# Rescheduling the front, tail and quantise jobs across the sixteen units of each pipelined attention slot

A Trainium2 kernel in raw Bass, reviewed for correctness before it was run.

## The reference

~~~python
import numpy as np
import jax
import jax.numpy as jnp
def _softmax(x, axis=-1):
    return jax.nn.softmax(x, axis=axis)
def _gelu(x):
    return jax.nn.gelu(x, approximate=True)
def _silu(x):
    return jax.nn.silu(x)
def _sigmoid(x):
    return jax.nn.sigmoid(x)
def _layernorm(x, axis=-1, eps=1e-05):
    m = jnp.mean(x, axis=axis, keepdims=True)
    v = jnp.var(x, axis=axis, keepdims=True)
    return (x - m) / jnp.sqrt(v + eps)
def _scatter_add(tgt, idx, src, axis=0):
    return tgt.at[idx].add(src)
def _segment_sum(src, seg, n):
    return jax.ops.segment_sum(src, seg, n)
kernel_name = 'mk_xattn_ffn_d1_seqx_r4_8eb517'
def setup_inputs(seed: int=0):
    np.random.seed(seed)
    _w = jnp.asarray
    def _rec_inputs():
        import jax
        import jax.numpy as jnp
        _rk = jax.random.key(seed)
        x = 7.22e-05 + 1 * jax.random.normal(jax.random.fold_in(_rk, 1), (16, 256, 256), jnp.float32)
        _lenS = 256 - jax.random.randint(jax.random.fold_in(_rk, 7), (16,), 0, max(1, 256 // 4) + 1, jnp.int32)
        _lenS2 = 256 - jax.random.randint(jax.random.fold_in(_rk, 8), (16,), 0, max(1, 256 // 4) + 1, jnp.int32)
        _ctx_1024P = jax.random.normal(jax.random.fold_in(_rk, 11), (16, 16, 256), jnp.float32)
        _ctx_1024c = jax.random.dirichlet(jax.random.fold_in(_rk, 511), 0.3 * jnp.ones((16,), jnp.float32), (16, 256))
        _ctx_1024t = jnp.einsum('bsk,bkd->bsd', _ctx_1024c, _ctx_1024P)
        _ctx_1024t = _ctx_1024t * jax.lax.rsqrt(jnp.mean(jnp.square(_ctx_1024t)) + 1e-12) * 0.953939
        ctx_1024 = 4.13588e-05 + 0.999923 * (_ctx_1024t + 0.3 * jax.random.normal(jax.random.fold_in(_rk, 611), (16, 256, 256), jnp.float32))
        return (x, ctx_1024)
    x, ctx_1024 = _rec_inputs()
    def _L0_xattn_setup():
        import jax, jax.numpy as jnp
        import numpy as np
        HEADS = 8
        DIM_HEAD = 64
        key = jax.random.key(seed)
        ks = jax.random.split(key, 9)
        B, N1, N2, D = (4, 512, 512, 256)
        inner = HEADS * DIM_HEAD
        s_in = 1.0 / np.sqrt(D)
        s_inner = 1.0 / np.sqrt(inner)
        return {'x1': jax.random.normal(ks[0], (B, N1, D), jnp.float32), 'x2': jax.random.normal(ks[1], (B, N2, D), jnp.float32), 'Wq1': jax.random.normal(ks[2], (D, inner), jnp.float32) * s_in, 'Wk1': jax.random.normal(ks[3], (D, inner), jnp.float32) * s_in, 'Wv1': jax.random.normal(ks[4], (D, inner), jnp.float32) * s_in, 'Wk2': jax.random.normal(ks[5], (D, inner), jnp.float32) * s_in, 'Wv2': jax.random.normal(ks[6], (D, inner), jnp.float32) * s_in, 'Wo': jax.random.normal(ks[7], (inner, D), jnp.float32) * s_inner, 'bo': jnp.zeros((D,), jnp.float32)}
    _L0_xattn_all = _L0_xattn_setup()
    _L0_xattn_in = {k: v for k, v in _L0_xattn_all.items() if k in ('Wq1', 'Wk1', 'Wv1', 'Wk2', 'Wv2', 'Wo', 'bo')}
    del _L0_xattn_all
    def _L0_ffn_setup():
        import jax, jax.numpy as jnp
        import numpy as np
        D_MODEL = 256
        EXPERT_DIM = 512
        N_EXPERTS = 8
        LN_EPS = 1e-05
        def _bit_quant(W):
            scale = jnp.clip(jnp.mean(jnp.abs(W), axis=-1, keepdims=True), 1e-05, None)
            w_q = jnp.clip(jnp.round(W / scale), -1.0, 1.0) * scale
            return W + jax.lax.stop_gradient(w_q - W)
        key = jax.random.key(seed)
        ks = jax.random.split(key, 7)
        x = jax.random.normal(ks[0], (4, 512, D_MODEL), dtype=jnp.float32)
        shared_w1 = jax.random.normal(ks[1], (EXPERT_DIM, D_MODEL), dtype=jnp.float32) / np.sqrt(EXPERT_DIM)
        shared_w2 = jax.random.normal(ks[2], (D_MODEL, EXPERT_DIM), dtype=jnp.float32) / np.sqrt(D_MODEL)
        expert_w1 = jax.random.normal(ks[3], (N_EXPERTS, EXPERT_DIM, D_MODEL), dtype=jnp.float32) / np.sqrt(EXPERT_DIM)
        expert_w2 = jax.random.normal(ks[4], (N_EXPERTS, D_MODEL, EXPERT_DIM), dtype=jnp.float32) / np.sqrt(D_MODEL)
        router_w = 0.02 * jax.random.normal(ks[5], (N_EXPERTS, D_MODEL), dtype=jnp.float32)
        ln_gamma = jnp.ones((D_MODEL,), dtype=jnp.float32)
        ln_beta = jnp.zeros((D_MODEL,), dtype=jnp.float32)
        return {'x': x, 'shared_w1': shared_w1, 'shared_w2': shared_w2, 'expert_w1': expert_w1, 'expert_w2': expert_w2, 'router_w': router_w, 'ln_gamma': ln_gamma, 'ln_beta': ln_beta}
    _L0_ffn_all = _L0_ffn_setup()
    _L0_ffn_in = {k: v for k, v in _L0_ffn_all.items() if k in ('shared_w1', 'shared_w2', 'expert_w1', 'expert_w2', 'router_w', 'ln_gamma', 'ln_beta')}
    del _L0_ffn_all
    return {'x': x, 'ctx_1024': ctx_1024, 'L0_xattn_Wq1': _L0_xattn_in['Wq1'], 'L0_xattn_Wk1': _L0_xattn_in['Wk1'], 'L0_xattn_Wv1': _L0_xattn_in['Wv1'], 'L0_xattn_Wk2': _L0_xattn_in['Wk2'], 'L0_xattn_Wv2': _L0_xattn_in['Wv2'], 'L0_xattn_Wo': _L0_xattn_in['Wo'], 'L0_xattn_bo': _L0_xattn_in['bo'], 'L0_ffn_shared_w1': _L0_ffn_in['shared_w1'], 'L0_ffn_shared_w2': _L0_ffn_in['shared_w2'], 'L0_ffn_expert_w1': _L0_ffn_in['expert_w1'], 'L0_ffn_expert_w2': _L0_ffn_in['expert_w2'], 'L0_ffn_router_w': _L0_ffn_in['router_w'], 'L0_ffn_ln_gamma': _L0_ffn_in['ln_gamma'], 'L0_ffn_ln_beta': _L0_ffn_in['ln_beta']}
def reference(x, ctx_1024, L0_xattn_Wq1, L0_xattn_Wk1, L0_xattn_Wv1, L0_xattn_Wk2, L0_xattn_Wv2, L0_xattn_Wo, L0_xattn_bo, L0_ffn_shared_w1, L0_ffn_shared_w2, L0_ffn_expert_w1, L0_ffn_expert_w2, L0_ffn_router_w, L0_ffn_ln_gamma, L0_ffn_ln_beta):
    import jax
    import jax.numpy as jnp
    def _L0_xattn_ref(x1, x2, Wq1, Wk1, Wv1, Wk2, Wv2, Wo, bo):
        import jax, jax.numpy as jnp
        import numpy as np
        HEADS = 8
        DIM_HEAD = 64
        h, d = (HEADS, DIM_HEAD)
        scale = d ** (-0.5)
        B, N1, _ = x1.shape
        N2 = x2.shape[1]
        def split_heads(t, n):
            return t.reshape(B, n, h, d)
        q1 = split_heads(x1 @ Wq1, N1)
        k1 = split_heads(x1 @ Wk1, N1)
        v1 = split_heads(x1 @ Wv1, N1)
        k2 = split_heads(x2 @ Wk2, N2)
        v2 = split_heads(x2 @ Wv2, N2)
        k = jnp.concatenate([k1, k2], axis=1)
        v = jnp.concatenate([v1, v2], axis=1)
        sim = jnp.einsum('bihd,bjhd->bhij', q1.astype(jnp.float32), k.astype(jnp.float32)) * scale
        attn = jax.nn.softmax(sim, axis=-1)
        out = jnp.einsum('bhij,bjhd->bihd', attn, v)
        out = out.reshape(B, N1, h * d)
        return out @ Wo + bo
    def _L0_ffn_ref(x, shared_w1, shared_w2, expert_w1, expert_w2, router_w, ln_gamma, ln_beta):
        import jax, jax.numpy as jnp
        import numpy as np
        D_MODEL = 256
        EXPERT_DIM = 512
        N_EXPERTS = 8
        LN_EPS = 1e-05
        def _bit_quant(W):
            scale = jnp.clip(jnp.mean(jnp.abs(W), axis=-1, keepdims=True), 1e-05, None)
            w_q = jnp.clip(jnp.round(W / scale), -1.0, 1.0) * scale
            return W + jax.lax.stop_gradient(w_q - W)
        mu = jnp.mean(x, axis=-1, keepdims=True)
        var = jnp.mean(jnp.square(x - mu), axis=-1, keepdims=True)
        h = (x - mu) / jnp.sqrt(var + LN_EPS) * ln_gamma + ln_beta
        sw1, sw2 = (_bit_quant(shared_w1), _bit_quant(shared_w2))
        shared_out = jax.nn.silu(jnp.einsum('btd,fd->btf', h, sw1)) @ sw2.T
        probs = jax.nn.softmax(h @ router_w.T, axis=-1)
        top_prob = jnp.max(probs, axis=-1)
        top_idx = jnp.argmax(probs, axis=-1)
        ew1, ew2 = (_bit_quant(expert_w1), _bit_quant(expert_w2))
        h1 = jax.nn.silu(jnp.einsum('btd,efd->ebtf', h, ew1))
        eo = jnp.einsum('ebtf,edf->ebtd', h1, ew2)
        gate = jax.nn.one_hot(top_idx, N_EXPERTS, dtype=h.dtype) * top_prob[..., None]
        routed_out = jnp.einsum('ebtd,bte->btd', eo, gate)
        return shared_out + routed_out
    x = x + _L0_xattn_ref(_layernorm(x, axis=-1), ctx_1024, L0_xattn_Wq1, L0_xattn_Wk1, L0_xattn_Wv1, L0_xattn_Wk2, L0_xattn_Wv2, L0_xattn_Wo, L0_xattn_bo)
    x = x + _L0_ffn_ref(_layernorm(x, axis=-1), L0_ffn_shared_w1, L0_ffn_shared_w2, L0_ffn_expert_w1, L0_ffn_expert_w2, L0_ffn_router_w, L0_ffn_ln_gamma, L0_ffn_ln_beta)
    return x
_drawn_inputs = setup_inputs
def setup_inputs(seed=0):
    import zlib
    import numpy as np
    out = dict(_drawn_inputs(seed))
    spreads = {'L0_xattn_bo': (0.0, 0.1), 'L0_ffn_ln_gamma': (1.0, 0.2), 'L0_ffn_ln_beta': (0.0, 0.296)}
    factors = {}
    for name, (base, spread) in spreads.items():
        noise = np.random.default_rng([zlib.crc32(name.encode()), seed]).standard_normal(out[name].shape)
        drawn = base * np.exp(spread * noise) if base else spread * noise
        out[name] = jnp.asarray(drawn.astype(out[name].dtype))
    for name, factor in factors.items():
        out[name] = (out[name] * factor).astype(out[name].dtype)
    return out
~~~

## The kernel before

This version passed the check below.

Parts that the change does not touch are left out, as marked.

~~~python
from contextlib import ExitStack
import concourse.bass as bass
from concourse import mybir
F32 = mybir.dt.float32
F16 = mybir.dt.float16
F32R = mybir.dt.float32r
I32 = mybir.dt.int32
U32 = mybir.dt.uint32
ALU = mybir.AluOpType
ACT = mybir.ActivationFunctionType
AX = mybir.AxisListType
P = 128
B, T, D = 16, 256, 256
HEADS, DH = 8, 64
INNER = HEADS * DH
KEYS = 2 * T
DC = D // P
IC = INNER // P
TB = T // P
KB = KEYS // P
UNITS = TB * HEADS
VW = DH + 1
E, FW = 8, 512
FC = FW // P
EPS = 1e-5
QSCALE = DH ** -0.5
HSCALE = 16.0
RSCALE = 64.0
TILES = B * TB
SLOTS = TILES + E
RING = 4
ABSENT = 8192
FC_CTX, V2, V3, FC_X, Q0, Q1, K0, K1, K2, K3, V0, V1, QUANT = range(13)
FRONT_AT = {0: FC_CTX, 2: V2, 3: V3, 4: FC_X, 5: Q0, 6: Q1, 7: K0, 8: K1, 9: K2, 10: K3, 11: V0, 12: V1, 15: QUANT}
FRONT = 13
SPLIT = 12
OT0, WO0, OT1, WO1, HT, ROUTER, UP0, UP1, DOWN = range(9)
TAIL_AT = {1: OT0, 3: WO0, 4: OT1, 6: WO1, 9: HT, 10: ROUTER, 11: UP0, 12: UP1, 15: DOWN}
TAIL = 9
SHARED_Q = 2
PREP = 3
def xattn_ffn(nc, x, ctx_in, wq1, wk1, wv1, wk2, wv2, wo, bo, sw1, sw2, ew1, ew2, router_w, gamma, beta, out):
    rows = nc.dram_tensor("rows", [B * T, 2 * D], F32, kind="Internal").ap()
    with ExitStack() as ctx:
        def sb(name, shape, dt):
            return ctx.enter_context(nc.sbuf_tensor(name, shape, dt))
        def bank(name):
            return ctx.enter_context(nc.psum_tensor(name, [P, 512], F32))
        def sem(name):
            return ctx.enter_context(nc.semaphore(name))
        ident = sb("ident", [P, P], F32)
        ident16 = sb("ident16", [P, P], F16)
        ones = sb("ones", [P, P], F32)
        below16 = sb("below16", [P, P], F16)
        ones16 = sb("ones16", [P, P], F16)
        minus_half = sb("minus_half", [P, TB], F32)
        WQ, WK1, WV1, WK2, WV2 = range(5)
        w_hi = sb("w_hi", [P, 5, DC, INNER], F32R)
        w_lo = sb("w_lo", [P, 5, DC, INNER], F32R)
# ... lines 60 to 115 left out
        S = [bank("S0"), bank("S1")]
        PT = [bank("PT0"), bank("PT1")]
        O = [bank("O0"), bank("O1")]
        FB = bank("FB")
        TBK = bank("TBK")
# ... lines 121 to 210 left out
        block = ctx.enter_context(nc.Block())
        def at_least(eng, s, value):
            if isinstance(value, int) and value <= 0:
                return
            eng.wait_ge(s, value)
        def slots(eng, body):
# ... lines 217 to 221 left out
            for b in range(B - 2, B + 1):
                body(b, b % 2, (b + 1) // 2)
        def is_static(b):
            return isinstance(b, int)
        def has_front(b):
            return not is_static(b) or b + 1 < B
        def has_attention(b):
            return not is_static(b) or 0 <= b < B
        def has_tail(b):
            return not is_static(b) or b >= 1
        def units_of(b):
# ... lines 233 to 304 left out
        def _(sp):
# ... lines 306 to 316 left out
            sp.dma_start(xb[:, :, :], x_v[0]).then_inc(xr_loaded, 16)
            sp.wait_ge(tern_ready, 1)
            sp.dma_start(raw_down, sw2.rearrange("(c p) f -> p c f", p=P)).then_inc(raw_loaded, 16)
            sp.wait_ge(prep_full, 1)
            sp.dma_start(small[0:1, :], bo.rearrange("(a n) -> a n", a=1)).then_inc(small_in, 16)
            def body(b, par, e):
                f, t, fp = b + 1, b - 1, 1 - par
                if has_front(b):
                    at_least(sp, tern_ready, f + SHARED_Q)
                    src = (ew1_v if fp == 0 else ew2_v)[bass.ds(e, 1)].rearrange("e p c d -> p (e c) d")
                    sp.dma_start(raw_up if fp == 0 else raw_down, src).then_inc(raw_loaded, 16)
                    if not is_static(b) or f + 1 < B:
                        nb = bass.ds(f + 1, 1)
                        sp.wait_ge(f_full, f * FRONT + SHARED_Q + FC_CTX + 1)
                        sp.dma_start(c_in[:, :, :], c_v[nb].rearrange("b p t d -> p (b t) d")).then_inc(c_loaded, 16)
                        sp.wait_ge(x1_ready, f + 1)
                        sp.dma_start(x_in[:, :, :], x_v[nb].rearrange("b p t d -> p (b t) d")).then_inc(x_loaded, 16)
                    for s in range(2):
                        sp.wait_ge(f_lo, f * SPLIT + Q0 + s + 1)
                        for odd in range(2):
                            for half in range(2):
                                sp.dma_start(q_st[fp][half * DH:(half + 1) * DH, 4 * s + odd:4 * s + odd + 3:2, :, :],
                                             q_stage[s][odd * DH:(odd + 1) * DH, :, :, :]).then_inc(q_stacked[s], 16)
                    for c in range(IC):
                        sp.wait_ge(f_lo, f * SPLIT + K0 + c + 1)
                        for odd in range(2):
                            for half in range(2):
# ... lines 344 to 356 left out
        def _(pool):
# ... lines 358 to 370 left out
            for i in range(2):
                g.memset(v_st[i][:, 0, :, :, DH:VW], 1.0).then_inc(const_ready, 1)
                g.memset(v_st[i][:, 1, :, :, DH:VW], 0.0).then_inc(const_ready, 1)
            def body(b, par, e):
                f, t = b + 1, b - 1
                if has_front(b):
                    pool.wait_ge(ve1_ready, f + 1)
                    g.tensor_tensor(rs1[:, :], ve1[:, :], minus_half[:, :], ALU.pow).then_inc(rs1_ready, 1)
                if has_tail(b):
# ... lines 380 to 386 left out
                    pool.wait_ge(h_hi_ready, t + 1)
                    g.tensor_tensor(ht_lo[:, :, :], ht[:, :, :], ht_hi[:, :, :], ALU.subtract).then_inc(h_lo_ready, 1)
                    for j in range(2):
                        pool.wait_ge(gate_ready, t * 2 + j + 1)
# ... lines 391 to 393 left out
                        g.tensor_tensor(g_lo[:, 2 * j:2 * j + 2, :], gate[j][:, :, :], g_hi[:, 2 * j:2 * j + 2, :],
                                        ALU.subtract).then_inc(g_lo_ready, 1)
                    pool.wait_ge(shared_ready, t + 1)
                    g.tensor_tensor(row[:, :, 0:D], row[:, :, 0:D], x2[:, :, :], ALU.add).then_inc(r_ready, 1)
            slots(pool, body)
            pool.wait_ge(rows_stored, 16 * B)
            g.iota(iota_lane, [[1, P]], base=0, channel_multiplier=0,
                   allow_small_or_imprecise_dtypes=True).then_inc(iota_ready, 1)
            g.iota(iota_tile, [[1, SLOTS]], base=0, channel_multiplier=0,
                   allow_small_or_imprecise_dtypes=True).then_inc(iota_ready, 1)
            g.iota(iota_tiles128, [[P, TILES]], base=0, channel_multiplier=0,
                   allow_small_or_imprecise_dtypes=True).then_inc(iota_ready, 1)
            g.iota(iota_tile1, [[1, TILES]], base=1, channel_multiplier=0,
                   allow_small_or_imprecise_dtypes=True).then_inc(iota_ready, 1)
            g.iota(iota_down, [[-1, E]], base=E, channel_multiplier=0,
                   allow_small_or_imprecise_dtypes=True).then_inc(iota_ready, 1)
            g.iota(iota_p, [[1, 1]], base=0, channel_multiplier=1,
                   allow_small_or_imprecise_dtypes=True).then_inc(iota_ready, 1)
            g.memset(ones32, 1.0).then_inc(iota_ready, 1)
            g.memset(row[:, :, :], 0.0).then_inc(zeroed, 1)
            pool.wait_ge(zeroed, 1)
            pool.wait_ge(table_ready, 1)
            def gather(a):
                if a >= RING:
                    pool.wait_ge(e_out, a - RING + 1)
                g.indirect_dma_start(out=g_rows[a % RING], out_offset=None, in_=rows,
                                     in_offset=bass.IndirectOffsetOnAxis(ap=slot_idx[:, a:a + 1], axis=0),
                                     bounds_check=B * T - 1, oob_is_err=False).then_inc(gathered[a % RING], 16)
            for a in range(RING):
                gather(a)
            for a in range(SLOTS):
# ... lines 425 to 429 left out
                g.indirect_dma_start(out=out, out_offset=bass.IndirectOffsetOnAxis(ap=slot_idx[:, a:a + 1], axis=0),
                                     in_=e_res[a % 2], in_offset=None,
                                     bounds_check=B * T - 1, oob_is_err=False).then_inc(stored[a % 2], 16)
                if a + RING < SLOTS:
                    gather(a + RING)
# ... lines 435 to 437 left out
        def _(act):
            a_ = nc.scalar.activation
            for n in range(5):
                act.wait_ge(weights_in, 16 * 6)
                a_(w_hi[:, n, :, :], landing[n].rearrange("p (c n) -> p c n", c=DC), ACT.Copy,
                   scale=QSCALE if n == WQ else 1.0).then_inc(w_hi_ready, 1)
            a_(wo_hi[:, :, :], landing[5].rearrange("p (c n) -> p c n", c=IC), ACT.Copy).then_inc(w_hi_ready, 1)
            def ternary_move(n, e, down):
                act.wait_ge(f_full, n[0])
                if down:
                    dst = down16[:, bass.ds(e, 1), :, :].rearrange("p a c d -> p (a c d)")
                else:
                    dst = up16[:, bass.ds(e, 1), :, :].rearrange("p a c f -> p (a c f)")
                a_(dst, fb16, ACT.Copy).then_inc(tern_moved, 1)
            ternary_move((1,), E, False)
            act.wait_ge(prep_full, 1)
            tbr = TBK[:, 0:DC * E].rearrange("p (c e) -> p c e", c=DC)
            a_(rw_hi[:, :, :], tbr, ACT.Copy, scale=RSCALE).then_inc(rw_hi_ready, 1)
            ternary_move((2,), E, True)
            act.wait_ge(prep_full, 2)
            a_(bo_row[:, :], TBK[:, 0:D], ACT.Copy).then_inc(prep_free, 1)
            act.wait_ge(prep_full, 3)
            a_(shared_row[:, :], TBK[:, 0:D], ACT.Copy).then_inc(prep_free, 1)
            act.wait_ge(gb_in, 32)
            act.wait_ge(half_up_ready, 1)
            def front_hi(b, par, e, j):
                f, fp = b + 1, 1 - par
                if j == QUANT:
                    ternary_move((f * FRONT + SHARED_Q + QUANT + 1,),
                                 e, fp == 1)
                    return
                act.wait_ge(f_full, f * FRONT + SHARED_Q + j + 1)
                if j in (FC_CTX, FC_X):
                    lo = T if j == FC_CTX else 0
                    a_(xt_hi[:, :, lo:lo + T], fb2, ACT.Copy).then_inc(f_hi, 1)
                elif j in (V0, V1, V2, V3):
                    jb = {V0: 0, V1: 1, V2: 2, V3: 3}[j]
                    a_(v_st[fp][:, 0, jb, :, 0:DH], fb_heads, ACT.Copy).then_inc(f_hi, 1)
                elif j in (Q0, Q1):
                    at_least(act, q_stacked[j - Q0], f * 64)
                    a_(q_stage[j - Q0][:, :, 0, :], fb2, ACT.Copy).then_inc(f_hi, 1)
                else:
                    c = j - K0
                    at_least(act, k_stacked[c % 2], f * 128 + 64 * (c // 2))
                    a_(k_stage[c % 2][:, 0, :], FB[:, :], ACT.Copy).then_inc(f_hi, 1)
            def tail_act(b, j):
                t = b - 1
                if j in (OT0, OT1):
                    act.wait_ge(t_full, t * TAIL + j + 1)
                    a_(ot_hi[:, :, :], TBK[:, :].rearrange("p (c t) -> p c t", c=IC), ACT.Copy)\
                        .then_inc(ot_hi_ready, 1)
                elif j == HT:
                    act.wait_ge(t_full, t * TAIL + j + 1)
                    for c in range(DC):
                        last = a_(ht[:, c, :], tb2[:, c, :], ACT.Identity, bias=gb[:, 1, c:c + 1], scale=gb[:, 0, c:c + 1])
                    last.then_inc(ht_ready, 1)
                    act.wait_ge(ht_ready, t + 1)
                    a_(ht_hi[:, :, :], ht[:, :, :], ACT.Copy).then_inc(h_hi_ready, 1)
                elif j == ROUTER:
                    act.wait_ge(t_full, t * TAIL + j + 1)
                    a_(logits[:, bass.ds(t * TB, TB), :], TBK[:, 0:TB * E].rearrange("p (t e) -> p t e", e=E),
                       ACT.Copy).then_inc(logits_ready, 1)
                elif j in (UP0, UP1):
                    act.wait_ge(t_full, t * TAIL + j + 1)
                    for c in range(2):
                        n = 2 * (j - UP0) + c
                        last = a_(th[:, c, :], tb2[:, c, :], ACT.Tanh, scale=half_up[:, n:n + 1])
                    last.then_inc(th_ready, 1)
            def body(b, par, e):
                for u in units_of(b):
                    g = b * UNITS + u
                    if has_attention(b):
                        act.wait_ge(max_ready, g + 1)
                        if not (is_static(b) and b == 0 and u < 2):
                            act.wait_ge(pt_ready, g - 1)
                        a_(probs[u % 2][:, :], S[u % 2][:, :], ACT.Exp, bias=neg_max[:, u % 4:u % 4 + 1])\
                            .then_inc(probs_ready, 1)
                    if (has_attention(b) and not (is_static(b) and b == 0 and u == 0)) or (is_static(b) and b == B and u == 0):
                        act.wait_ge(pt_ready, g)
                        if not (is_static(b) and b == 0 and u < 3):
                            act.wait_ge(pv_done, g - 2)
                        a_(pt_hi[(u + 1) % 2][:, :, :], PT[(u + 1) % 2][:, :].rearrange("p (k i) -> p k i", k=KB),
                           ACT.Copy).then_inc(pt_hi_ready, 1)
                    if has_front(b) and u in FRONT_AT:
                        front_hi(b, par, e, FRONT_AT[u])
                    if has_tail(b) and u in TAIL_AT:
                        tail_act(b, TAIL_AT[u])
            slots(act, body)
            act.wait_ge(dve_step, 2)
            a_(exps, exps, ACT.Exp, scale=1.0 / RSCALE).then_inc(exps_ready, 1)
            for n in range(4):
                act.wait_ge(rowscale_full, n + 1)
                a_(row_scales[:, 2 * n:2 * n + 2, :], FB[:, :].rearrange("p (e d) -> p e d", e=2), ACT.Copy)\
                    .then_inc(rowscale_free, 1)
            def split_ht(a, s):
                act.wait_ge(e_ht_full, a + 1)
                v = S[s][:, 0:DC * P].rearrange("p (c t) -> p c t", c=DC)
                if not (is_static(a) and a < 2):
                    act.wait_ge(e_ht_lo, a - 1)
                for c in range(DC):
                    last = a_(e_htf[s][:, c, :], v[:, c, :], ACT.Identity, bias=gb[:, 1, c:c + 1], scale=gb[:, 0, c:c + 1])
                last.then_inc(e_ht, 1)
                act.wait_ge(e_ht, a + 1)
                if not (is_static(a) and a < 2):
                    act.wait_ge(e_up_full, a - 1)
                a_(e_hth[s], e_htf[s], ACT.Copy).then_inc(e_ht_hi, 1)
            def tanh_and_hi(a, s):
                act.wait_ge(e_u, a + 1)
                a_(e_tanh[s], e_up[s], ACT.Tanh, scale=1.0 / HSCALE).then_inc(e_th, 1)
                act.wait_ge(e_g, a + 1)
                if not (is_static(a) and a < 2):
                    act.wait_ge(e_down_full, a - 1)
                a_(e_gh[s], e_gate[s], ACT.Copy).then_inc(e_g_hi, 1)
            split_ht(0, 0)
            split_ht(1, 1)
            tanh_and_hi(0, 0)
            split_ht(2, 0)
            tanh_and_hi(1, 1)
            with act.Fori(1, SLOTS // 2 - 1) as i:
                split_ht(i * 2 + 1, 1)
                tanh_and_hi(i * 2, 0)
                split_ht(i * 2 + 2, 0)
                tanh_and_hi(i * 2 + 1, 1)
            split_ht(SLOTS - 1, 1)
            tanh_and_hi(SLOTS - 2, 0)
            tanh_and_hi(SLOTS - 1, 1)
        @block.vector
        def _(dve):
            v = nc.vector
            for n in range(5):
                dve.wait_ge(w_hi_ready, n + 1)
                v.scalar_tensor_tensor(w_lo[:, n, :, :].rearrange("p c n -> p (c n)"), landing[n],
                                       QSCALE if n == WQ else 1.0,
                                       w_hi[:, n, :, :].rearrange("p c n -> p (c n)").bitcast(F32),
                                       ALU.mult, ALU.subtract).then_inc(w_lo_ready, 1)
            dve.wait_ge(w_hi_ready, 6)
            v.tensor_tensor(wo_lo[:, :, :], landing[5].rearrange("p (c n) -> p c n", c=IC),
                            wo_hi[:, :, :].bitcast(F32), ALU.subtract).then_inc(w_lo_ready, 1)
            def quantise(n, e, down):
                cols, width = (DC, FW) if down else (FC, D)
                raw = raw_down if down else raw_up
                dve.wait_ge(raw_loaded, (n + 1) * 16)
                v.tensor_reduce(w_abs[:, 0:cols], raw, AX.X, ALU.add, apply_absolute_value=True).then_inc(abs_ready, 1)
                dve.wait_ge(abs_ready, n + 1)
                v.tensor_scalar(w_abs[:, 0:cols], w_abs[:, 0:cols], 1.0 / width, EPS, ALU.mult, ALU.max)\
                    .then_inc(scale_ready, 1)
                dve.wait_ge(scale_ready, n + 1)
                v.tensor_scalar(w_half[:, 0, 0:cols], w_abs[:, 0:cols], 0.5, None, ALU.mult).then_inc(half_ready, 1)
                v.tensor_scalar(w_half[:, 1, 0:cols], w_abs[:, 0:cols], -0.5, None, ALU.mult).then_inc(half_ready, 1)
                dst = (down_scale if down else up_scale)[:, bass.ds(e, 1), 0:cols].rearrange("p a c -> p (a c)")
                v.tensor_scalar(dst, w_abs[:, 0:cols], 1.0 / HSCALE if down else HSCALE / 2, None, ALU.mult)\
                    .then_inc(half_ready, 1)
                if is_static(n) and n == 0:
                    v.tensor_scalar(half_up[:, :], w_abs[:, :], 0.5, None, ALU.mult).then_inc(half_up_ready, 1)
                dve.wait_ge(half_ready, n * 3 + 3)
                at_least(dve, f_full, quant_job(n - 1))
                bc = [w_half[:, i, 0:cols].unsqueeze(2).broadcast_to([P, cols, 1024 // cols]) for i in range(2)]
                v.tensor_tensor(above[:, :].rearrange("p (c d) -> p c d", c=cols), raw, bc[0], ALU.is_gt)\
                    .then_inc(sign_ready, 1)
                v.tensor_tensor(under[:, :].rearrange("p (c d) -> p c d", c=cols), raw, bc[1], ALU.is_lt)\
                    .then_inc(sign_ready, 1)
                dve.wait_ge(sign_ready, n * 2 + 2)
                v.tensor_tensor(above[:, :], above[:, :], under[:, :], ALU.subtract).then_inc(tern_ready, 1)
            def quant_job(n):
                if is_static(n) and n < SHARED_Q:
                    return n + 1
                return (n - SHARED_Q) * FRONT + SHARED_Q + QUANT + 1
            quantise(0, E, False)
            dve.wait_ge(rw_hi_ready, 1)
            v.scalar_tensor_tensor(rw_lo[:, :, :].rearrange("p c e -> p (c e)"), TBK[:, 0:DC * E], RSCALE,
                                   rw_hi[:, :, :].rearrange("p c e -> p (c e)"), ALU.mult, ALU.subtract)\
                .then_inc(prep_free, 1)
            quantise(1, E, True)
            dve.wait_ge(half_ready, 6)
            for c in range(DC):
                v.tensor_scalar(diag[:, c, :], ident[:, :], down_scale[:, E, c:c + 1], None, ALU.mult)\
                    .then_inc(diag_ready, 1)
            def settle(s, value):
                dve.wait_ge(s, value)
                v.memset(pause[:, :], 0.0)
            def layernorm_front(b):
                f = b + 1
                dve.wait_ge(x_loaded, (f + 1) * 16)
                for i in range(TB):
                    v.bn_stats(st1[:, i, :], x_in[:, i, :]).then_inc(stats1, 1)
                settle(stats1, f * 2 + 2)
                for i in range(TB):
                    v.bn_aggr(mv1[:, i, :], st1[:, i, :]).then_inc(var1, 1)
                dve.wait_ge(var1, f * 2 + 2)
                v.tensor_scalar(ve1[:, :], mv1[:, :, 1], EPS, None, ALU.add).then_inc(ve1_ready, 1)
            def normalise_front(b):
                f = b + 1
                dve.wait_ge(rs1_ready, f + 1)
                for i in range(TB):
                    last = v.tensor_scalar(x1[:, i, :], x_in[:, i, :], mv1[:, i, 0:1], rs1[:, i:i + 1],
                                           ALU.subtract, ALU.mult)
                last.then_inc(x1_ready, 1)
            def front_lo(b, par, j):
                f, fp = b + 1, 1 - par
                if j == QUANT:
# ... lines 638 to 648 left out
                elif j in (Q0, Q1):
                    s = j - Q0
                    v.tensor_tensor(q_stage[s][:, :, 1, :], fb2, q_stage[s][:, :, 0, :], ALU.subtract).then_inc(f_lo, 1)
                else:
                    s = (j - K0) % 2
                    v.tensor_tensor(k_stage[s][:, 1, :], FB[:, :], k_stage[s][:, 0, :], ALU.subtract).then_inc(f_lo, 1)
            def normalise_heads(n, k):
                o4 = O[k % 2][:, 0:4 * VW].rearrange("p (h d) -> p h d", h=4)
                dve.wait_ge(pv_done, (n + 1) * 4)
                v.reciprocal(inv_sum[:, :], o4[:, :, DH]).then_inc(inv_ready, 1)
                dve.wait_ge(inv_ready, n + 1)
                dst = o_sb[:, k // 2, (k % 2) * 4 * DH:(k % 2 + 1) * 4 * DH].rearrange("p (h d) -> p h d", h=4)
                v.tensor_tensor(dst, o4[:, :, 0:DH], inv_sum[:, :].unsqueeze(2).broadcast_to([P, 4, DH]), ALU.mult)\
                    .then_inc(normed, 1)
            def tail_dve(b, j):
                t = b - 1
                if j in (OT0, OT1):
                    dve.wait_ge(ot_hi_ready, t * 2 + (j == OT1) + 1)
                    v.tensor_tensor(ot_lo[:, :, :], TBK[:, :].rearrange("p (c t) -> p c t", c=IC),
                                    ot_hi[:, :, :].bitcast(F32), ALU.subtract).then_inc(ot_lo_ready, 1)
                elif j in (WO0, WO1):
                    i = int(j == WO1)
# ... lines 671 to 691 left out
                    v.tensor_tensor(row[:, :, 0:D], tb2, shared_row[:, :].unsqueeze(1).broadcast_to([P, TB, D]),
                                    ALU.mult).then_inc(shared_ready, 1)
            def layernorm_tail(b):
                t = b - 1
                dve.wait_ge(rs2_ready, t + 1)
                at_least(dve, rows_stored, t * 16)
                for i in range(TB):
                    last = v.tensor_scalar(row[:, i, D:2 * D], x2[:, i, :], mv2[:, i, 0:1], rs2[:, i:i + 1],
                                           ALU.subtract, ALU.mult)
                last.then_inc(hn_ready, 1)
            def gate_hi(b, n):
                t = b - 1
                dve.wait_ge(gated, t * 2 + n + 1)
                v.tensor_copy(g_hi[:, 2 * n:2 * n + 2, :], gate[n][:, :, :]).then_inc(g_hi_ready, 1)
            def body(b, par, e):
                for u in units_of(b):
                    g = b * UNITS + u
                    if has_attention(b):
                        dve.wait_ge(scores_ready, g + 1)
                        v.tensor_reduce(neg_max[:, u % 4:u % 4 + 1], S[u % 2][:, :], AX.X, ALU.max, negate=True)\
                            .then_inc(max_ready, 1)
                    if (has_attention(b) and not (is_static(b) and b == 0 and u == 0)) or (is_static(b) and b == B and u == 0):
                        s = (u + 1) % 2
                        dve.wait_ge(pt_hi_ready, g)
                        v.tensor_tensor(pt_lo[s][:, :, :], PT[s][:, :].rearrange("p (k i) -> p k i", k=KB),
                                        pt_hi[s][:, :, :], ALU.subtract).then_inc(pt_lo_ready, 1)
                    if u % 4 == 1 and ((has_attention(b) and not (is_static(b) and b == 0 and u == 1)) or
                                       (is_static(b) and b == B and u == 1)):
                        normalise_heads(b * 4 + u // 4 - 1, (u // 4 - 1) % 4)
                    if has_front(b):
                        if u == 0:
                            layernorm_front(b)
                        if u == 2:
                            normalise_front(b)
                        if u in FRONT_AT:
                            front_lo(b, par, FRONT_AT[u])
                        if u == 13:
                            quantise(b + 1 + SHARED_Q, e, par == 0)
                    if has_tail(b):
                        if u in TAIL_AT:
                            tail_dve(b, TAIL_AT[u])
                        if u == 8:
                            layernorm_tail(b)
                        if u == 12:
                            gate_hi(b, 0)
                        if u == 13:
                            gate_hi(b, 1)
            slots(dve, body)
            step = [0]
            def then(ins):
                step[0] += 1
                ins.then_inc(dve_step, 1)
                dve.wait_ge(dve_step, step[0])
            def spread(ap, shape, axis):
                return ap.unsqueeze(axis).broadcast_to(shape)
            TE = [P, TILES, E]
            dve.wait_ge(logits_ready, B)
            dve.wait_ge(iota_ready, 7)
            then(v.tensor_reduce(top, logits[:, :, :], AX.X, ALU.max))
            then(v.tensor_tensor(exps, logits[:, :, :], spread(top, TE, 2), ALU.subtract))
            then(v.tensor_tensor(score_e, logits[:, :, :], spread(top, TE, 2), ALU.is_equal))
            then(v.tensor_tensor(score_e, score_e, spread(iota_down, TE, 1), ALU.mult))
            then(v.tensor_reduce(top, score_e, AX.X, ALU.max))
# ... lines 755 to 786 left out
            TL, TA = [P, TILES, P], [P, TILES, SLOTS]
# ... lines 788 to 793 left out
            EA = [P, SLOTS, E]
# ... lines 795 to 810 left out
            def split_lo(a, s):
                dve.wait_ge(e_ht_hi, a + 1)
                v.tensor_tensor(e_htl[s], e_htf[s], e_hth[s], ALU.subtract).then_inc(e_ht_lo, 1)
            def gate_up(a, s):
                e = dve.value_load(tile_ei[0:1, bass.ds(a, 1)], min_val=0, max_val=E - 1)
# ... lines 816 to 821 left out
            def gate_out(a, s):
                dve.wait_ge(e_th, a + 1)
                v.scalar_tensor_tensor(e_gate[s], e_tanh[s], 1.0, e_up[s], ALU.add, ALU.mult).then_inc(e_g, 1)
                dve.wait_ge(e_g_hi, a + 1)
                v.tensor_tensor(e_gl[s], e_gate[s], e_gh[s], ALU.subtract).then_inc(e_g_lo, 1)
            def scale_out(a, s):
                e = dve.value_load(tile_ei[0:1, bass.ds(a, 1)], min_val=0, max_val=E - 1)
# ... lines 829 to 858 left out
        def _(pe):
            mm = nc.tensor.matmul
            pe.wait_ge(const_ready, 13)
            def transpose_ternary(n, down):
                pe.wait_ge(tern_ready, n + 1)
                for i in range(8):
                    outer, inner = (i // DC, i % DC) if down else (i // FC, i % FC)
                    cols, width = (inner * FW + outer * P, FW) if down else (inner * D + outer * P, D)
                    last = nc.tensor.transpose(fb16[:, i * P:(i + 1) * P], above[:, cols:cols + P], ident16[:, :])
                last.then_inc(f_full, 1)
            transpose_ternary(0, False)
            pe.wait_ge(rw_in, 16)
# ... lines 871 to 876 left out
            pe.wait_ge(prep_free, 1)
            mm(TBK[:, 0:D], ones[0:1, :], small[0:1, :], start=True, stop=True).then_inc(prep_full, 1)
            pe.wait_ge(diag_ready, DC)
            pe.wait_ge(prep_free, 2)
            mm(TBK[:, 0:D], ones[:, :], diag[:, :, :], start=True, stop=True).then_inc(prep_full, 1)
            pe.wait_ge(prep_free, PREP)
            pe.wait_ge(w_lo_ready, 6)
            def front_job(b, par, j):
                f, fp = b + 1, 1 - par
                if j == FC_CTX:
                    pe.wait_ge(tern_moved, f + SHARED_Q)
                    pe.wait_ge(c_loaded, (f + 1) * 16)
                else:
# ... lines 890 to 912 left out
                else:
                    cols = slice((j - K0) * P, (j - K0 + 1) * P)
                    for k, w in enumerate((WK1, WK2)):
                        last = split_product(fb2[:, k, :], [(w_hi[:, w, c, cols], w_lo[:, w, c, cols],
                                                             xt_hi[:, c, k * T:(k + 1) * T], xt_lo[:, c, k * T:(k + 1) * T])
                                                            for c in range(DC)])
                last.then_inc(f_full, 1)
            def scores(b, par, u):
                g = b * UNITS + u
                ib, h = u // HEADS, u % HEADS
# ... lines 923 to 932 left out
            def transpose_probs(g, s, ring):
# ... lines 934 to 936 left out
                for k in range(KB):
                    last = nc.tensor.transpose(PT[s][:, k * P:(k + 1) * P], probs[s][:, k * P:(k + 1) * P], ident[:, :])
                last.then_inc(pt_ready, 1)
            def weigh_values(g, u, par, group, ring):
                h, k = u % HEADS, u // 4
                if u % 4 == 0 and ring:
# ... lines 943 to 945 left out
                for jb in range(KB):
                    mm(o1, pt_hi[u % 2][:, jb, :], v_st[par][:, 0, jb, h, :], start=(jb == 0), stop=False)
                    mm(o1, pt_hi[u % 2][:, jb, :], v_st[par][:, 1, jb, h, :], start=False, stop=False)
                    last = mm(o1, pt_lo[u % 2][:, jb, :], v_st[par][:, 0, jb, h, :], start=False, stop=(jb == KB - 1))
                last.then_inc(pv_done, 1)
            def tail_job(b, j):
                t = b - 1
                read, count = {OT0: (shared_ready, t), WO0: (ot_lo_ready, t * 2 + 1), OT1: (x2_ready, t * 2 + 1),
# ... lines 954 to 978 left out
                elif j in (UP0, UP1):
                    for k in range(2):
                        n = 2 * (j - UP0) + k
                        for c in range(DC):
                            w = up16[:, E, c, n * P:(n + 1) * P]
                            mm(tb2[:, k, :], w, ht_hi[:, c, :], start=(c == 0), stop=False)
                            last = mm(tb2[:, k, :], w, ht_lo[:, c, :], start=False, stop=(c == DC - 1))
                else:
                    pe.wait_ge(g_lo_ready, t * 2 + 2)
                    for i in range(TB):
                        tok = slice(i * P, (i + 1) * P)
                        for c in range(FC):
                            mm(tb2[:, i, :], g_hi[:, c, tok], down16[:, E, c, :], start=(c == 0), stop=False)
                            last = mm(tb2[:, i, :], g_lo[:, c, tok], down16[:, E, c, :], start=False, stop=(c == FC - 1))
                last.then_inc(t_full, 1)
            def body(b, par, e):
                last_slot = is_static(b) and b == B
                for u in units_of(b):
                    g = b * UNITS + u
                    if has_attention(b):
                        scores(b, par, u)
                    if has_front(b) and u in FRONT_AT:
                        front_job(b, par, FRONT_AT[u])
                    if (has_attention(b) and not (is_static(b) and b == 0 and u == 0)) or (last_slot and u == 0):
                        transpose_probs(g - 1, (u + 1) % 2, not (is_static(b) and g - 1 < 2))
                    if has_tail(b) and u in TAIL_AT:
                        tail_job(b, TAIL_AT[u])
                    if (has_attention(b) and not (is_static(b) and b == 0 and u < 2)) or (last_slot and u < 2):
                        pu = (u - 2) % UNITS
                        pp = par if u >= 2 else 1 - par
                        weigh_values(g - 2, pu, pp, b * 4 + (u - 2) // 4, not (is_static(b) and g - 2 < 8))
            slots(pe, body)
            pe.wait_ge(onehot_ready, 1)
            mm(S[0][:, 0:TILES * E], below16[:, :], hot16, start=True, stop=True)
            mm(S[1][:, 0:TILES * E], ones16[:, :], hot16, start=True, stop=True).then_inc(ranks_ready, 1)
            pe.wait_ge(dmat_ready, 1)
            for n in range(4):
                at_least(pe, rowscale_free, n)
                mm(FB[:, :], ones[:, :], diag_all[:, n * 512:(n + 1) * 512], start=True, stop=True)\
                    .then_inc(rowscale_full, 1)
            pe.wait_ge(maps_ready, 4)
            for n, m in enumerate((map_ids, map_probs)):
                for i in range(TILES):
                    last = mm(TBK[:, n * 2 * SLOTS:(n + 1) * 2 * SLOTS].rearrange("p (g a) -> p g a", g=2),
                              lane_hot[:, i, :], m[:, i, :, :], start=(i == 0), stop=(i == TILES - 1))
            last.then_inc(slots_ready, 1)
            pe.wait_ge(table_ready, 1)
            def rows_to_columns(a, s, k, n):
                pe.wait_ge(gathered[k], (n + 1) * 16)
                if not (is_static(a) and a < 2):
                    pe.wait_ge(e_ht, a - 1)
                for c in range(DC):
                    last = nc.tensor.transpose(S[s][:, c * P:(c + 1) * P], g_rows[k][:, D + c * P:D + (c + 1) * P],
                                               ident[:, :])
                last.then_inc(e_ht_full, 1)
            def up(a, s):
# ... lines 1035 to 1044 left out
                last.then_inc(e_up_full, 1)
            def down(a, s):
                e = pe.value_load(tile_ei[0:1, bass.ds(a, 1)], min_val=0, max_val=E - 1)
                pe.wait_ge(e_g_lo, a + 1)
# ... lines 1049 to 1072 left out
_INS = ["x", "ctx_1024", "L0_xattn_Wq1", "L0_xattn_Wk1", "L0_xattn_Wv1", "L0_xattn_Wk2", "L0_xattn_Wv2",
        "L0_xattn_Wo", "L0_xattn_bo", "L0_ffn_shared_w1", "L0_ffn_shared_w2", "L0_ffn_expert_w1",
        "L0_ffn_expert_w2", "L0_ffn_router_w", "L0_ffn_ln_gamma", "L0_ffn_ln_beta"]
def kernel(**inputs):
# ... lines 1077 to 1081 left out
    for name in _INS:
        a = np.ascontiguousarray(inputs[name])
        arrays[f"in_{name}"] = a
        args.append(nc.dram_tensor(f"in_{name}", a.shape, mybir.dt.from_np(a.dtype), kind="ExternalInput").ap())
    out = nc.dram_tensor("out", [B * T, D], F32, kind="ExternalOutput").ap()
# ... lines 1087 to 1090 left out
~~~

## The change

The change takes latency out of the per-unit loop of the fused attention and FFN pipeline. PE now issues scores, probability transposes and value products first and the side jobs (tail, then front) last. ACT and DVE evacuate a side job one unit later, so they find its result ready instead of stalling. The ternary quantisation is cut into four stages spread over units 6, 8, 11 and 13, and the tail chain starts earlier so that its long dependency path fits inside the slot.

~~~diff
--- before.py
+++ after.py
@@ -30,13 +30,14 @@
 SLOTS = TILES + E
 RING = 4
 ABSENT = 8192
 FC_CTX, V2, V3, FC_X, Q0, Q1, K0, K1, K2, K3, V0, V1, QUANT = range(13)
-FRONT_AT = {0: FC_CTX, 2: V2, 3: V3, 4: FC_X, 5: Q0, 6: Q1, 7: K0, 8: K1, 9: K2, 10: K3, 11: V0, 12: V1, 15: QUANT}
+FRONT_AT = {0: FC_CTX, 2: V2, 3: V3, 4: FC_X, 5: Q0, 6: Q1, 7: K0, 8: K1, 9: K2, 10: K3, 11: V0, 12: V1, 14: QUANT}
+QUANTISE_AT = {6: 0, 8: 1, 11: 2, 13: 3}
 FRONT = 13
 SPLIT = 12
 OT0, WO0, OT1, WO1, HT, ROUTER, UP0, UP1, DOWN = range(9)
-TAIL_AT = {1: OT0, 3: WO0, 4: OT1, 6: WO1, 9: HT, 10: ROUTER, 11: UP0, 12: UP1, 15: DOWN}
+TAIL_AT = {0: OT0, 1: WO0, 2: OT1, 3: WO1, 6: HT, 8: ROUTER, 9: UP0, 10: UP1, 14: DOWN}
 TAIL = 9
 SHARED_Q = 2
 PREP = 3
 def xattn_ffn(nc, x, ctx_in, wq1, wk1, wv1, wk2, wv2, wo, bo, sw1, sw2, ew1, ew2, router_w, gamma, beta, out):
@@ -505,24 +506,24 @@
                     last.then_inc(th_ready, 1)
             def body(b, par, e):
                 for u in units_of(b):
                     g = b * UNITS + u
+                    if has_front(b) and u - 1 in FRONT_AT:
+                        front_hi(b, par, e, FRONT_AT[u - 1])
+                    if (has_attention(b) and not (is_static(b) and b == 0 and u == 0)) or (is_static(b) and b == B and u == 0):
+                        act.wait_ge(pt_ready, g)
+                        if not (is_static(b) and b == 0 and u < 3):
+                            act.wait_ge(pv_done, g - 2)
+                        a_(pt_hi[(u + 1) % 2][:, :, :], PT[(u + 1) % 2][:, :].rearrange("p (k i) -> p k i", k=KB),
+                           ACT.Copy).then_inc(pt_hi_ready, 1)
                     if has_attention(b):
                         act.wait_ge(max_ready, g + 1)
                         if not (is_static(b) and b == 0 and u < 2):
                             act.wait_ge(pt_ready, g - 1)
                         a_(probs[u % 2][:, :], S[u % 2][:, :], ACT.Exp, bias=neg_max[:, u % 4:u % 4 + 1])\
                             .then_inc(probs_ready, 1)
-                    if (has_attention(b) and not (is_static(b) and b == 0 and u == 0)) or (is_static(b) and b == B and u == 0):
-                        act.wait_ge(pt_ready, g)
-                        if not (is_static(b) and b == 0 and u < 3):
-                            act.wait_ge(pv_done, g - 2)
-                        a_(pt_hi[(u + 1) % 2][:, :, :], PT[(u + 1) % 2][:, :].rearrange("p (k i) -> p k i", k=KB),
-                           ACT.Copy).then_inc(pt_hi_ready, 1)
-                    if has_front(b) and u in FRONT_AT:
-                        front_hi(b, par, e, FRONT_AT[u])
-                    if has_tail(b) and u in TAIL_AT:
-                        tail_act(b, TAIL_AT[u])
+                    if has_tail(b) and u - 1 in TAIL_AT:
+                        tail_act(b, TAIL_AT[u - 1])
             slots(act, body)
             act.wait_ge(dve_step, 2)
             a_(exps, exps, ACT.Exp, scale=1.0 / RSCALE).then_inc(exps_ready, 1)
             for n in range(4):
@@ -572,11 +573,25 @@
                                        ALU.mult, ALU.subtract).then_inc(w_lo_ready, 1)
             dve.wait_ge(w_hi_ready, 6)
             v.tensor_tensor(wo_lo[:, :, :], landing[5].rearrange("p (c n) -> p c n", c=IC),
                             wo_hi[:, :, :].bitcast(F32), ALU.subtract).then_inc(w_lo_ready, 1)
-            def quantise(n, e, down):
+            def quantise(n, e, down, stage):
                 cols, width = (DC, FW) if down else (FC, D)
                 raw = raw_down if down else raw_up
+                if stage == 0:
+                    row_scale(n, e, cols, width, raw, down)
+                    return
+                if stage == 1:
+                    dve.wait_ge(half_ready, n * 3 + 3)
+                    at_least(dve, f_full, quant_job(n - 1))
+                if stage < 3:
+                    side = w_half[:, stage - 1, 0:cols].unsqueeze(2).broadcast_to([P, cols, 1024 // cols])
+                    dst = (above, under)[stage - 1][:, :].rearrange("p (c d) -> p c d", c=cols)
+                    v.tensor_tensor(dst, raw, side, ALU.is_gt if stage == 1 else ALU.is_lt).then_inc(sign_ready, 1)
+                    return
+                dve.wait_ge(sign_ready, n * 2 + 2)
+                v.tensor_tensor(above[:, :], above[:, :], under[:, :], ALU.subtract).then_inc(tern_ready, 1)
+            def row_scale(n, e, cols, width, raw, down):
                 dve.wait_ge(raw_loaded, (n + 1) * 16)
                 v.tensor_reduce(w_abs[:, 0:cols], raw, AX.X, ALU.add, apply_absolute_value=True).then_inc(abs_ready, 1)
                 dve.wait_ge(abs_ready, n + 1)
                 v.tensor_scalar(w_abs[:, 0:cols], w_abs[:, 0:cols], 1.0 / width, EPS, ALU.mult, ALU.max)\
@@ -588,27 +603,20 @@
                 v.tensor_scalar(dst, w_abs[:, 0:cols], 1.0 / HSCALE if down else HSCALE / 2, None, ALU.mult)\
                     .then_inc(half_ready, 1)
                 if is_static(n) and n == 0:
                     v.tensor_scalar(half_up[:, :], w_abs[:, :], 0.5, None, ALU.mult).then_inc(half_up_ready, 1)
-                dve.wait_ge(half_ready, n * 3 + 3)
-                at_least(dve, f_full, quant_job(n - 1))
-                bc = [w_half[:, i, 0:cols].unsqueeze(2).broadcast_to([P, cols, 1024 // cols]) for i in range(2)]
-                v.tensor_tensor(above[:, :].rearrange("p (c d) -> p c d", c=cols), raw, bc[0], ALU.is_gt)\
-                    .then_inc(sign_ready, 1)
-                v.tensor_tensor(under[:, :].rearrange("p (c d) -> p c d", c=cols), raw, bc[1], ALU.is_lt)\
-                    .then_inc(sign_ready, 1)
-                dve.wait_ge(sign_ready, n * 2 + 2)
-                v.tensor_tensor(above[:, :], above[:, :], under[:, :], ALU.subtract).then_inc(tern_ready, 1)
             def quant_job(n):
                 if is_static(n) and n < SHARED_Q:
                     return n + 1
                 return (n - SHARED_Q) * FRONT + SHARED_Q + QUANT + 1
-            quantise(0, E, False)
+            for stage in range(4):
+                quantise(0, E, False, stage)
             dve.wait_ge(rw_hi_ready, 1)
             v.scalar_tensor_tensor(rw_lo[:, :, :].rearrange("p c e -> p (c e)"), TBK[:, 0:DC * E], RSCALE,
                                    rw_hi[:, :, :].rearrange("p c e -> p (c e)"), ALU.mult, ALU.subtract)\
                 .then_inc(prep_free, 1)
-            quantise(1, E, True)
+            for stage in range(4):
+                quantise(1, E, True, stage)
             dve.wait_ge(half_ready, 6)
             for c in range(DC):
                 v.tensor_scalar(diag[:, c, :], ident[:, :], down_scale[:, E, c:c + 1], None, ALU.mult)\
                     .then_inc(diag_ready, 1)
@@ -709,8 +717,10 @@
                     if has_attention(b):
                         dve.wait_ge(scores_ready, g + 1)
                         v.tensor_reduce(neg_max[:, u % 4:u % 4 + 1], S[u % 2][:, :], AX.X, ALU.max, negate=True)\
                             .then_inc(max_ready, 1)
+                    if has_front(b) and u - 1 in FRONT_AT:
+                        front_lo(b, par, FRONT_AT[u - 1])
                     if (has_attention(b) and not (is_static(b) and b == 0 and u == 0)) or (is_static(b) and b == B and u == 0):
                         s = (u + 1) % 2
                         dve.wait_ge(pt_hi_ready, g)
                         v.tensor_tensor(pt_lo[s][:, :, :], PT[s][:, :].rearrange("p (k i) -> p k i", k=KB),
@@ -722,16 +732,14 @@
                         if u == 0:
                             layernorm_front(b)
                         if u == 2:
                             normalise_front(b)
-                        if u in FRONT_AT:
-                            front_lo(b, par, FRONT_AT[u])
-                        if u == 13:
-                            quantise(b + 1 + SHARED_Q, e, par == 0)
+                        if u in QUANTISE_AT:
+                            quantise(b + 1 + SHARED_Q, e, par == 0, QUANTISE_AT[u])
                     if has_tail(b):
-                        if u in TAIL_AT:
-                            tail_dve(b, TAIL_AT[u])
-                        if u == 8:
+                        if u - 1 in TAIL_AT:
+                            tail_dve(b, TAIL_AT[u - 1])
+                        if u == 5:
                             layernorm_tail(b)
                         if u == 12:
                             gate_hi(b, 0)
                         if u == 13:
@@ -996,18 +1004,18 @@
                 for u in units_of(b):
                     g = b * UNITS + u
                     if has_attention(b):
                         scores(b, par, u)
-                    if has_front(b) and u in FRONT_AT:
-                        front_job(b, par, FRONT_AT[u])
                     if (has_attention(b) and not (is_static(b) and b == 0 and u == 0)) or (last_slot and u == 0):
                         transpose_probs(g - 1, (u + 1) % 2, not (is_static(b) and g - 1 < 2))
-                    if has_tail(b) and u in TAIL_AT:
-                        tail_job(b, TAIL_AT[u])
                     if (has_attention(b) and not (is_static(b) and b == 0 and u < 2)) or (last_slot and u < 2):
                         pu = (u - 2) % UNITS
                         pp = par if u >= 2 else 1 - par
                         weigh_values(g - 2, pu, pp, b * 4 + (u - 2) // 4, not (is_static(b) and g - 2 < 8))
+                    if has_tail(b) and u in TAIL_AT:
+                        tail_job(b, TAIL_AT[u])
+                    if has_front(b) and u in FRONT_AT:
+                        front_job(b, par, FRONT_AT[u])
             slots(pe, body)
             pe.wait_ge(onehot_ready, 1)
             mm(S[0][:, 0:TILES * E], below16[:, :], hot16, start=True, stop=True)
             mm(S[1][:, 0:TILES * E], ones16[:, :], hot16, start=True, stop=True).then_inc(ranks_ready, 1)
~~~

## The check

The check is the build for the chip, then a run in the instruction-level simulator with its race detector on. The run must end, and the outputs must be finite and agree with the reference within bounds. The ways it can end:

A. it passes
B. a data race: two accesses to the same memory (SBUF, PSUM or DRAM) that nothing orders, a PSUM bank conflict among them
C. a semaphore race: a wait that different increments can meet, or an increment or clear that is not ordered with a wait and can change what the wait sees
D. deadlock or hang: instructions wait on each other for ever, whether the build finds the cycle, the simulator stops, or the run times out
E. NaN or inf turns up in an output or on the way
F. wrong values: finite, but they differ from the reference by more than the check allows
G. a read of memory that was never written or still holds another tile's data, or an access out of bounds
H. the build refuses the kernel: no space, an operand or instruction that the hardware rules do not allow, or a check of the builder such as low-precision accumulation
I. the chip stops the program with an error

## The review, before the run

**Job counts.** `FRONT_AT` and `TAIL_AT` keep their order, so every `f_full`, `f_lo`, `f_hi` and `t_full` index still names the same job. The last keys are 14, and consumers test `u - 1`, so the last evacuation falls in unit 15 of the same slot. Nothing spills over or is dropped at slots -1 and B. At `u = 0` the key is -1, which neither table holds.

**Attention ring.**
- PE at unit u runs scores(g), transpose(g-1), weigh(g-2).
- ACT runs `front_hi` for u-1, then pt_hi(g-1), then exp(g).
- pt_hi needs `pt_ready >= g`, which is this unit's transpose. That transpose needs only exp(g-1) from ACT's previous unit.
- `pv_done >= g - 2` comes from PE unit u-1.
- exp(g) needs DVE's first operation of the unit, which needs scores(g), PE's first operation.

There is no cycle.

**Deadlock through the late side jobs.**
- WO0 (PE u=1) needs `ot_lo` from the end of DVE u=1. That path goes through `front_lo` of FC_CTX (PE u=0), `normalise_heads` (`pv_done >= 16b`, from weigh at PE u=1, now ahead of the tail) and `tail_act` after exp. All of these are issued before WO0.
- OT1 (u=2) needs x2 from DVE u=2 and heads normalised at DVE u=1.
- WO1 (u=3) needs `ot_lo` at DVE u=3. ACT u=3 first waits for V2, issued at PE u=2.
- `layernorm_tail` at u=5 follows WO1's evacuation at u=4. HT runs at 6 and ROUTER at 8.
- UP0 (9) waits on ACT u=9, and UP1 (10) on DVE u=10.
- `gate_hi` at 12 and 13 precedes DOWN at 14.

**OT0 moved to u=0.** Its `normed` wait is not shown. It cannot be 4b: in the old order OT0 at u=1 preceded that unit's `weigh_values`, which `normalise_heads` at u=1 needs, so the old kernel would have hung. It therefore needs only groups finished in slot b-1. Even without an explicit wait, weigh at u=0 has already waited for DVE u=15 of that slot.

**o_sb reuse.** Block 0 is rewritten at DVE u=5 after PE's u=5 weigh, which follows OT0. Block 1 second half is written at u=1, before OT1 reads it. The next batch rewrites block 1 from u=13.

**SP order.** `layernorm_tail` waits for `rows_stored` t*16 three units earlier than before. In slot b, SP reaches its tail part only after K3's `f_lo`. A store or xb load there would have hung the old version, so both were issued in slot b-1.

**x2 against Pool's read.** Slots B-1 and B have tails but no `rs1` wait. The old order must therefore already have come from `r_ready` or from SP's xb load, and neither moves.

**Quantise.**
- `sign_ready` still rises twice and is waited at `n * 2 + 2`. `half_ready` rises three times and is waited at `n * 3 + 3` in stage 1.
- `above` is overwritten only after `quant_job(n - 1)`, the previous slot's QUANT.
- `raw` is read until u=11, and SP reloads it after `tern_ready` (u=13).
- The new `w_half` is written after the previous stage 3 waited for both compares.
- QUANT at PE u=14 follows stage 3.
- The prologue runs all four stages in the old order.

**PSUM banks.** FB passes PE to ACT (`f_hi`) to DVE (`f_lo`) to PE, with QUANT closed by `tern_moved`. TBK has the same one-owner chain. PT and S alternate behind unchanged semaphores.

**v_st.** Units 14 and 15 of the previous batch read `v_st[1 - par]` at u=0 and 1. V2's writers wait for PE u=2. Readers in the next slot come after QUANT, which reuses FB and so follows V1's `f_lo`.

**Shapes and numerics.** The operands and arithmetic of every instruction are the same. `row_scale` receives all the names it uses.

The least trusted place is the tail chain packed into units 0 to 5, because part of its waits and any buffer aliasing are in omitted lines.

A 88%, B 4%, C 1%, D 4%, E 0.5%, F 1%, G 0.5%, H 0.5%, I 0.5%

Forecast: A

## The result

The version passed the check.

## Which parts matter

Each of these was run through the same check:

- the change without its part at lines 509 to 524 (from `if has_attention(b):`) of the kernel before: passed the check

## Why

The side jobs' counts stay valid because their waits count jobs, not units. `FRONT_AT` and `TAIL_AT` keep their key order, so job j of batch f still raises `f_full` and `f_lo` to the same values, and job j of tail t the same `t_full`. The last key is 14, and ACT and DVE test `u - 1`, so every evacuation falls inside its own slot. A key of 15 in either table would have lost its evacuation, because unit 16 does not exist.

**PE order and the earlier tail.** In PE's code, `weigh_values` at u=1 now stands before WO0. On DVE at u=1, `normalise_heads` stands before `tail_dve(b, TAIL_AT[u - 1])`, which evacuates OT0. With n = 4b-1 it waits for `pv_done` at (n+1)*4 = 16b, the value raised by `weigh_values` at PE u=1. WO0 is listed with `(ot_lo_ready, t * 2 + 1)`, raised after that. Had the new `TAIL_AT` and the new DVE order been used with the old PE order, WO0 would have stood before the weighing: PE waits for DVE, DVE for `pv_done`, and PE holds the weighing behind WO0. That deadlock is read from the code; not run.

**Tail before transpose.** WO1 at PE u=3 needs OT1's evacuation at DVE u=3 (WO1's own wait is in lines left out), whose `pt_lo` needs ACT's `pt_hi` of that unit, which needs `transpose_probs` at PE u=3. That call stands before the tail. The reverse order would hang (not run).

**o_sb.** OT0 at PE u=0 stands before the weighing at u=5. The `pv_done` of that weighing admits the `normalise_heads` that rewrites block 0, and matmuls complete in program order. OT1 is listed with `(x2_ready, t * 2 + 1)`. DVE reaches WO0's evacuation at u=2, after the normalising at u=1, so block 1 is complete when OT1 reads it.

**The ACT order.** The run without the part at lines 509 to 524 passed. It keeps ACT's old body, with exp first and `front_hi` and `tail_act` for job u in unit u, beside the new PE, DVE and tables. So moving ACT's work by a unit is not needed to pass the check. ACT waits on `f_full`, `t_full` and `pt_ready` by job number, and DVE evacuates after `ot_hi_ready`-style counts that an earlier ACT raises earlier. In both orders exp(g) waits for DVE's first operation of the unit, which needs PE's first, and for `pt_ready` g-1, raised by PE's transpose of the unit before. pt_hi(g-1) needs PE's transpose and `pv_done` g-2 from the unit before.

**Quantise in stages.** Stage 0 raises `half_ready` by three, and stage 1 waits for `n * 3 + 3`. Stages 1 and 2 raise `sign_ready` by two, and stage 3 waits for `n * 2 + 2`. Stage 1 keeps `at_least(dve, f_full, quant_job(n - 1))`, so `above` is not overwritten while PE transposes the previous batch. SP reloads a raw buffer only after `tern_ready`. QUANT at PE u=14 follows stage 3 at DVE u=13. Exchanging keys 13 and 14 would hang: PE's QUANT at u=13 would wait for DVE u=14, whose maximum needs `scores` at PE u=14 (not run).

**Not settled.** The waits of `scores`, `tail_job`, `weigh_values` and SP's row store stand partly in lines left out; that they suffice rests on the pass. No run separates the PE order, the DVE order, the tables and the quantise split, and none gives a time.

## On a chip

A simulator pass leaves open the exact overlap of engines on real timing: the Trainium skill's PSUM — Partial Sum Buffer says that two engines touching one bank and quadrant at once raise an error and that the hardware does not arbitrate, and this kernel hands FB, TBK, S and PT between PE, ACT and DVE, and O between PE and DVE, by semaphores and each engine's program order. It also leaves open the speed that the reordering is meant to gain. No chip run is shown.

## The review in hindsight

The forecast was right. The deciding step was the WO0 line: it placed `normalise_heads` and its `pv_done >= 16b` on DVE ahead of OT0's evacuation, and saw that weighing at PE u=1 is "now ahead of the tail". That is where the new `TAIL_AT` and the new PE order depend on each other. The review could have said outright that the new table and DVE order with the old PE order would hang.

The ring argument for ACT, that exp(g) and pt_hi(g-1) each wait for PE and DVE work that needs nothing later from ACT, also covers the attention work in the old ACT order, and the run with that part left out agrees. The review did not mark the ACT reordering as unnecessary for correctness.

The counts for the quantise stages were worked from printed lines. The statements on `x2` against Pool and on SP's stores were arguments from the old version having passed, and were given as such. The 4% for deadlock and 4% for a race were reasonable while parts of the waits were not in view.

## What to carry to other kernels

When jobs in a software pipeline move between units, first check that semaphore values name jobs by index and that the job order is unchanged. Then, for each job that moves earlier, list in code order on every engine what must finish first, including unrelated work that the other engine does ahead of the evacuation. A moved job and a reordered issue loop may be safe only together, while another engine's reordering may be free; here a simulator run with ACT's old order also passed. Evacuating one unit late needs the last key to leave room for it inside the slot.
